# A change to a kernel

A Trainium2 kernel in raw Bass. Each change is traced through the code before it is run; then its result is given, and at the end why.

## The inputs

From the reference program:

~~~python
kernel_name = 'mk_rec_standalone_d1_rec_124048'
_drawn_inputs = setup_inputs
def setup_inputs(seed: int = 0):
    np.random.seed(seed)
    _w = jnp.asarray
    def _rec_inputs():
        import jax
        import jax.numpy as jnp
        _rk = jax.random.key(seed)
        r_inputs = -0.0002422 + 0.999987 * jax.random.normal(jax.random.fold_in(_rk, 1), (16384, 50, 64), jnp.float32)
        r_domain_ids = jax.random.randint(jax.random.fold_in(_rk, 2), (16384,), 1, 9, jnp.int32)
        return r_inputs, r_domain_ids
    r_inputs, r_domain_ids = _rec_inputs()
    def _L0_rec_setup():
        import jax, jax.numpy as jnp
        import numpy as np
        B, F, E, H, D = (8192, 50, 64, 2, 8)
        HD = E // H
        EPS = 1e-06
        key = jax.random.key(seed)
        ks = jax.random.split(key, 8)
        std = 0.05
        inputs = jax.random.normal(ks[0], (B, F, E), jnp.float32)
        domain_ids = jax.random.randint(ks[1], (B,), 1, D + 1)
        W_Query_domains = jax.random.normal(ks[2], (D, E, E), jnp.float32) * std
        W_key = jax.random.normal(ks[3], (E, E), jnp.float32) * std
        W_Value = jax.random.normal(ks[4], (E, E), jnp.float32) * std
        W_Res = jax.random.normal(ks[5], (E, E), jnp.float32) * std
        ln_scale = jax.random.normal(ks[6], (D, E), jnp.float32) * std
        ln_bias = jax.random.normal(ks[7], (D, E), jnp.float32) * std
        return dict(inputs=inputs, domain_ids=domain_ids, W_Query_domains=W_Query_domains, W_key=W_key, W_Value=W_Value, W_Res=W_Res, ln_scale=ln_scale, ln_bias=ln_bias)
    _L0_rec_all = _L0_rec_setup()
    _L0_rec_in = {k: v for k, v in _L0_rec_all.items() if k in ('W_Query_domains', 'W_key', 'W_Value', 'W_Res', 'ln_scale', 'ln_bias', )}
    del _L0_rec_all
    return {
        "r_inputs": r_inputs,
        "r_domain_ids": r_domain_ids,
        "L0_rec_W_Query_domains": _L0_rec_in["W_Query_domains"],
        "L0_rec_W_key": _L0_rec_in["W_key"],
        "L0_rec_W_Value": _L0_rec_in["W_Value"],
        "L0_rec_W_Res": _L0_rec_in["W_Res"],
        "L0_rec_ln_scale": _L0_rec_in["ln_scale"],
        "L0_rec_ln_bias": _L0_rec_in["ln_bias"],
    }
def setup_inputs(seed=0):
    import zlib
    import numpy as np
    out = dict(_drawn_inputs(seed))
    spreads = {}
    factors = {}
    for name, (base, spread) in spreads.items():
        noise = np.random.default_rng([zlib.crc32(name.encode()), seed]).standard_normal(out[name].shape)
        drawn = base * np.exp(spread * noise) if base else spread * noise
        out[name] = jnp.asarray(drawn.astype(out[name].dtype))
    for name, factor in factors.items():
        out[name] = (out[name] * factor).astype(out[name].dtype)
    return out
~~~

## The kernel

This version passes the check below. Parts that the changes do not touch are left out, as marked.

~~~python
from contextlib import ExitStack
import concourse.bass as bass
from concourse import mybir
ALU = mybir.AluOpType
ACT = mybir.ActivationFunctionType
F32 = mybir.dt.float32
I32 = mybir.dt.int32
AX_X = mybir.AxisListType.X
F, E, H, D = 50, 64, 2, 8
HD = E // H
EPS = 1e-6
P = 128
PC = 5
GS = 2 * PC
U = 5
ITS = 5
NP = PC * U * ITS
SB = 2 * NP
FI = F // ITS
TOK = 2 * F
W = PC * TOK
HW_ = W // 2
PIECE = FI * E
RING = 2 * NP
ROUND = float(3 << 22)
LUMPS = [(0, 4), (4, 3), (7, 3)]
BUF3 = [0, 1, 2, 0, 1]
AGO3 = [2, 2, 5, 3, 3]
OHB = 4
GQ = 4
def windows_to_spans(windows):
    edges = sorted({e for w in windows.values() for e in w})
    for lo, hi in zip(edges, edges[1:]):
        on = {n for n, (a, b) in windows.items() if a <= lo and hi <= b}
        if on:
            yield lo, hi, on
def over(eng, windows, body):
    for lo, hi, on in windows_to_spans(windows):
        if hi - lo == 1:
            body(lo, on)
        else:
            with eng.Fori(lo, hi) as t:
                body(t, on)
def ge(eng, sem, value):
    if isinstance(value, int) and value <= 0:
        return
    eng.wait_ge(sem, value)
def build(nc, x, ids, w_q, w_k, w_v, w_res, ln_scale, ln_bias, out):
    B = x.shape[0]
    C = B // P
    NBLK = -(-(B + D * (GS - 1)) // SB)
    SLOTS = NBLK * SB
    NG = SLOTS // GS
    NI = NBLK * ITS
    a_tab = nc.dram_tensor("a_scratch", [D, P, 2 * P], F32, kind="Internal").ap()
    gb_tab = nc.dram_tensor("gb_scratch", [D, 2 * E], F32, kind="Internal").ap()
    x_rows = x.rearrange("b (q f) e -> (b q) (f e)", q=ITS)
    out_rows = out.rearrange("b (q f) e -> (b q) (f e)", q=ITS)
    with ExitStack() as ctx:
        def sb(name, shape, dt=F32):
            return ctx.enter_context(nc.sbuf_tensor(name, shape, dt))
        def sem(name):
            return ctx.enter_context(nc.semaphore(name))
        ps_t, ps_s, ps_pt, ps_v, ps_av, ps_rt, ps_xt, ps_bk = (
            ctx.enter_context(nc.psum_tensor(n, [P, 512], F32))
            for n in ("ps_t", "ps_s", "ps_pt", "ps_v", "ps_av", "ps_rt", "ps_xt", "ps_bk"))
        a_banks = [(ps_av, ps_rt), (ps_xt, ps_bk)]
        ident = sb("ident", [P, P])
        perm_id = sb("perm_id", [P, P])
        wv = sb("wv", [P, E])
        wres = sb("wres", [P, P])
        vmask = sb("vmask", [P, 2])
        mhalf = sb("mhalf", [P, 2 * FI])
        idx_tab = sb("idx_tab", [P, NI * 2], I32)
        dom_tab = sb("dom_tab", [P, NBLK], I32)
        gdom = sb("gdom", [1, NG], I32)
        xin = sb("xin", [P, 2, FI, E])
        xint = sb("xint", [P, FI, 2, E])
        xt = sb("xt", [P, F, RING])
        xbd = sb("xbd", [P, 3, PC, 2, F])
        a_sb = sb("a_sb", [P, U, 2 * P])
        t_sb = sb("t_sb", [P, 3, PC, H, F])
        e_sb = sb("e_sb", [P, U, W])
        pt_sb = sb("pt_sb", [P, 3, W])
        vbd = sb("vbd", [P, U, PC, H, 2, HD])
        rt_sb = sb("rt_sb", [P, U, F, PC])
        yt = sb("yt", [P, F, RING])
        yst = sb("yst", [P, FI, NP])
        r_sb = sb("r_sb", [P, 2, FI, E])
        c_sb = sb("c_sb", [P, 2, FI, E])
        sq_sb = sb("sq_sb", [P, 2, FI, E])
        n_sb = sb("n_sb", [P, 2, FI, E])
        o_sb = sb("o_sb", [P, 2, FI, E])
        gb_sb = sb("gb_sb", [P, 2, E])
        mx = sb("mx", [P, U, 2 * PC])
        sm = sb("sm", [P, U, 2 * PC])
        rc = sb("rc", [P, U, 2 * PC])
        lsum = sb("lsum", [P, 2 * FI])
        lmean = sb("lmean", [P, 2 * FI])
        lsq = sb("lsq", [P, 2 * FI])
        lvar = sb("lvar", [P, 2 * FI])
        rstd = sb("rstd", [P, 2 * FI])
# ... lines 103 to 107 left out
        def scratch(n, parts=P):
            at[0] += n
            assert at[0] <= F * RING
            return ytf[0:parts, at[0] - n:at[0]]
# ... lines 112 to 137 left out
        xtf = xt[:, :, :].rearrange("p f r -> p (f r)")
# ... lines 139 to 141 left out
        o0 = 3 * NG
        wq_in = xtf[0:E, o0:o0 + D * E].rearrange("p (d o) -> p d o", d=D)
        wqt = xtf[0:E, o0 + D * E:o0 + 2 * D * E].rearrange("p (d o) -> p d o", d=D)
        wk_in = xtf[0:E, o0 + 2 * D * E:o0 + 2 * D * E + E]
        wkt = xtf[0:E, o0 + 2 * D * E + E:o0 + 2 * D * E + 2 * E]
        o0 += 2 * D * E + 2 * E
        a_st = xtf[:, o0:o0 + D * 2 * P].rearrange("p (d n) -> p d n", d=D)
        assert o0 + D * 2 * P <= F * RING
        names = """ids_in w_in wk_in_s wvr_in gb_in_s gb_done samp oh_done perm_mm pool_c
            dve_c act_c cnt_ps wt_ps a_ps a_wr setup_pool setup_dve setup_act
            x_in y_in o_out g_in
            t_mm s_mm rt_mm v_mm pt_mm av_mm xt_mm bk_mm
            t_ev rt_ev v_ev e_exp pt_ev xt_ev bk_ev sq_done
            xc_done xbd_done max_done sub_done sum_done rc_done y_add lsum_done lmean_done c_done lsq_done
            lvar_done n_done e_norm rstd_done x_idx_done o_idx_done g_idx_done pool_go gam_done o_done""".split()
        S = {n: sem(n) for n in names}
        a_in = [sem(f"a_in{u}") for u in range(U)]
        block = ctx.enter_context(nc.Block())
        XT, A_LOAD, FRONT, LAG = (0, NI), (4, NI + 4), (5, NI + 5), (6, NI + 6)
        YST, BK, LN, OUT = (10, NI + 10), (11, NI + 11), (12, NI + 12), (13, NI + 13)
        def lagged(on, u, lag):
            return ("lag" if u < lag else "front") in on
        def chunk(t, u, lag=0):
            return (t - 5) * U + (u - lag)
        @block.sync
        def _(sp):
            sp.dma_start(ids_i, ids.rearrange("(p c) -> p c", p=P)).then_inc(S["ids_in"], 16)
            sp.dma_start(wq_in, w_q.rearrange("d e o -> e d o")).then_inc(S["w_in"], 16)
            sp.dma_start(wk_in, w_k).then_inc(S["wk_in_s"], 16)
            sp.wait_ge(S["setup_pool"], 1)
            for s in range(2):
                sp.dma_start(wv[s * E:(s + 1) * E, :], w_v).then_inc(S["wvr_in"], 16)
                for h in range(H):
                    c0 = h * E + s * HD
                    sp.dma_start(wres[s * E:(s + 1) * E, c0:c0 + HD],
                                 w_res[:, h * HD:(h + 1) * HD]).then_inc(S["wvr_in"], 16)
            sp.dma_start(gb_sb[0:D, 0, :], ln_scale).then_inc(S["gb_in_s"], 16)
            sp.dma_start(gb_sb[0:D, 1, :], ln_bias).then_inc(S["gb_in_s"], 16)
            sp.wait_ge(S["gb_in_s"], 32)
            sp.dma_start(gb_tab, gb_sb[0:D, :, :].rearrange("d a e -> d (a e)")).then_inc(S["gb_done"], 16)
            sp.wait_ge(S["setup_act"], 1)
            sp.dma_start(a_tab.rearrange("d p n -> p d n"), a_st).then_inc(S["a_wr"], 16)
            sp.wait_ge(S["a_wr"], 16)
            sp.wait_ge(S["gb_done"], 16)
            sp.wait_ge(S["setup_dve"], 1)
            def body(t, on):
                for u in range(U):
                    if "a" in on:
                        c = (t - 4) * U + u
                        if "a_wait" in on:
                            sp.wait_ge(S["t_mm"], c - U + 1)
                        d = sp.value_load(gdom[0:1, bass.ds(c, 1)], min_val=0, max_val=D - 1)
                        sp.dma_start(a_sb[:, u, :], a_tab[bass.ds(d, 1), :, :].rearrange("a p n -> p (a n)")
                                     ).then_inc(a_in[u], 16)
                    if u == U - 1 and "yst" in on:
                        j = t - 10
                        sp.wait_ge(S["y_add"], NI * U if "late" in on else (t - 5) * U)
                        if "yst_wait" in on:
                            sp.wait_ge(S["bk_mm"], j * 3)
                        sp.dma_start(yst[:, :, :], yt[:, bass.ds(j % ITS * FI, FI),
                                                      bass.ds(j // ITS % 2 * NP, NP)]).then_inc(S["y_in"], 16)
            over(sp, {"first": (0, 1), "a": A_LOAD, "a_wait": (5, NI + 4), "yst_wait": (11, NI + 10), "yst": YST, "late": (NI + 5, NI + 10)}, body)
        @block.gpsimd
        def _(pool):
            n = [0]
            def link(ins):
                n[0] += 1
                ins.then_inc(S["pool_c"], 1)
                pool.wait_ge(S["pool_c"], n[0])
            link(nc.gpsimd.memset(wres[:, :], 0.0))
            nc.gpsimd.memset(xbd[:, :, :, :, :], 0.0).then_inc(S["setup_pool"], 1)
            link(nc.gpsimd.memset(ident[:, :], 0.0))
            link(nc.gpsimd.affine_select(out=ident[:, :], in_=ident[:, :], compare_op=ALU.not_equal, fill=1.0,
# ... lines 215 to 228 left out
            link(nc.gpsimd.memset(mhalf[:, :], -0.5))
            link(nc.gpsimd.memset(xin[:, :, :, :], 0.0))
            link(nc.gpsimd.memset(o_sb[:, :, :, :], 0.0))
            nc.gpsimd.memset(a_st, 0.0).then_inc(S["setup_pool"], 1)
            pool.wait_ge(S["setup_dve"], 2)
            def gather_x(t):
                nc.gpsimd.tensor_copy(x_idx[:, :], idx_tab[:, bass.ds(t * 2, 2)]).then_inc(S["x_idx_done"], 1)
                pool.wait_ge(S["x_idx_done"], t + 1)
                pool.sem_inc(S["pool_go"], 1)
                for s in range(2):
                    pool.indirect_dma_start(
                        xin[:, s, :, :].rearrange("p f e -> p (f e)"), None, x_rows,
                        bass.IndirectOffsetOnAxis(x_idx[:, s:s + 1], 0),
                        bounds_check=B * ITS - 1, oob_is_err=False).then_inc(S["x_in"], 16)
# ... lines 243 to 248 left out
            def body(t, on):
                if "x0" in on:
                    gather_x(0)
                for u in range(U):
                    if lagged(on, u, 2):
                        c, b = chunk(t, u, 2), (u - 2) % U
                        pool.wait_ge(S["rc_done"], c + 1)
                        v = e_sb[0:TOK, b, :].rearrange("p (g j) -> p g j", j=F)
                        r = rc[0:TOK, b, :].rearrange("p (g a) -> p g a", a=1).to_broadcast([TOK, 2 * PC, F])
                        nc.gpsimd.tensor_tensor(v, v, r, ALU.mult).then_inc(S["e_norm"], 1)
                    if "out" in on and u < GQ:
                        k = t - 13
                        g = 2 * FI // GQ
                        nv, ov = (a[0:NP, :, :, :].rearrange("p s f e -> p (s f) e")[:, u * g:(u + 1) * g, :]
                                  for a in (n_sb, o_sb))
                        if u == 0:
                            pool.wait_ge(S["n_done"], k + 1)
                            pool.wait_ge(S["g_in"], (k + 1) * 16)
                        gam, bet = (gb_sb[0:NP, a:a + 1, :].to_broadcast([NP, g, E]) for a in (0, 1))
                        nc.gpsimd.tensor_tensor(nv, nv, gam, ALU.mult).then_inc(S["gam_done"], 1)
                        if u == 0:
                            ge(pool, S["o_out"], k * 32)
                        pool.wait_ge(S["gam_done"], k * GQ + u + 1)
                        nc.gpsimd.tensor_tensor(ov, nv, bet, ALU.add).then_inc(S["o_done"], 1)
                        if u == GQ - 1:
                            nc.gpsimd.tensor_copy(o_idx[:, :], idx_tab[:, bass.ds(k * 2, 2)]
                                                  ).then_inc(S["o_idx_done"], 1)
                            pool.wait_ge(S["o_idx_done"], k + 1)
                            pool.wait_ge(S["o_done"], (k + 1) * GQ)
                            pool.sem_inc(S["pool_go"], 1)
                            for s in range(2):
                                pool.indirect_dma_start(
                                    out_rows, bass.IndirectOffsetOnAxis(o_idx[:, s:s + 1], 0),
                                    o_sb[:, s, :, :].rearrange("p f e -> p (f e)"), None,
                                    bounds_check=B * ITS - 1, oob_is_err=False).then_inc(S["o_out"], 16)
                    if u == 2 and "ln" in on:
                        k = t - 12
                        pool.wait_ge(S["lvar_done"], k + 1)
                        nc.gpsimd.tensor_tensor(rstd[0:NP, :], lvar[0:NP, :], mhalf[0:NP, :], ALU.pow
                                                ).then_inc(S["rstd_done"], 1)
                    if u == 1 and "x" in on:
                        pool.wait_ge(S["xc_done"], t + 1)
                        gather_x(t + 1)
                    if u == U - 1 and "gb" in on:
                        gather_gb(t - 12)
# ... lines 294 to 297 left out
        def _(dve):
            n = [0]
            def link(ins):
                n[0] += 1
                ins.then_inc(S["dve_c"], 1)
                dve.wait_ge(S["dve_c"], n[0])
# ... lines 304 to 351 left out
            def domains(k, a, b, parts):
                src = None
                for d in range(D - 1):
                    dst = (a, b)[d % 2]
                    if d == 0:
                        link(nc.vector.tensor_scalar(dst, k, gend[0:parts, 0:1], None, ALU.is_ge))
                    else:
                        link(nc.vector.scalar_tensor_tensor(out=dst, in0=k, scalar=gend[0:parts, d:d + 1], in1=src,
                                                            op0=ALU.is_ge, op1=ALU.add))
                    src = dst
                return src
            g = domains(ghk, gd1, gd2, 1)
            nc.vector.tensor_copy(gdom[:, :], g).then_inc(S["setup_dve"], 1)
            link(nc.vector.tensor_scalar(pdiv, pcol, 1.0 / PC, -0.5 + 0.5 / PC, ALU.mult, ALU.add))
            link(nc.vector.tensor_scalar(pcol, pdiv, ROUND, None, ALU.add))
            link(nc.vector.tensor_scalar(pdiv, pcol, ROUND, None, ALU.subtract))
# ... lines 368 to 380 left out
            for q in range(ITS):
                link(nc.vector.tensor_scalar(tab[:, :, q, :], pm_f.rearrange("p (n s) -> p n s", s=2), float(ITS),
                                             float(q), ALU.mult, ALU.add))
            nc.vector.tensor_copy(idx_tab[:, :], pm5).then_inc(S["setup_dve"], 1)
            def body(t, on):
                k = t - 12
                for u in range(U):
                    if lagged(on, u, 5):
                        c, b = chunk(t, u, 5), u
                        dve.wait_ge(S["av_mm"], c + 1)
                        dve.wait_ge(S["rt_ev"], c + 1)
# ... lines 392 to 394 left out
                        for h in range(H):
                            r = slice(h * E, (h + 1) * E)
                            av = ps_av[r, 0:W].rearrange("p (q a i) -> p a i q", q=PC, a=H)[:, h, :, :]
                            last = nc.vector.tensor_tensor(yt[r, :, bass.ds(off, PC)], av, rt_sb[r, b, :, :], ALU.add)
                        last.then_inc(S["y_add"], 1)
                    if "front" in on:
                        c, b = chunk(t, u), BUF3[u]
                        if u == 0 and "xt_on" in on:
                            dve.wait_ge(S["xt_ev"], t * 3)
                        ge(dve, S["s_mm"], c - AGO3[u] + 1)
                        ge(dve, S["v_mm"], c - AGO3[u] + 1)
                        off = c % (U * ITS * 2) * PC
                        for s in range(2):
                            r = slice(s * E, (s + 1) * E)
                            last = nc.vector.tensor_copy(xbd[r, b, :, s, :].rearrange("p q f -> p f q"),
                                                         xt[r, :, bass.ds(off, PC)])
                        last.then_inc(S["xbd_done"], 1)
                    if lagged(on, u, 2):
                        c, b = chunk(t, u, 2), (u - 2) % U
                        dve.wait_ge(S["e_exp"], c + 1)
                        ge(dve, S["rc_done"], c - 4)
                        nc.vector.tensor_reduce(out=sm[0:TOK, b, :], in_=e_sb[0:TOK, b, :].rearrange(
                            "p (g j) -> p g j", j=F), axis=AX_X, op=ALU.add).then_inc(S["sum_done"], 1)
                    sv = ps_s[0:TOK, 0:W].rearrange("p (g j) -> p g j", j=F)
# ... lines 419 to 424 left out
                    if lagged(on, u, 2):
                        c, b = chunk(t, u, 2), (u - 2) % U
                        dve.wait_ge(S["sum_done"], c + 1)
                        ge(dve, S["e_norm"], c - 4)
                        nc.vector.reciprocal(rc[0:TOK, b, :], sm[0:TOK, b, :]).then_inc(S["rc_done"], 1)
                    if lagged(on, u, 1):
                        c, b = chunk(t, u, 1), (u - 1) % U
                        dve.wait_ge(S["max_done"], c + 1)
# ... lines 433 to 436 left out
                    if "ln" in on:
                        rv, cv, qv, nv = (a[0:NP, :, :, :].rearrange("p s f e -> p (s f) e")
                                          for a in (r_sb, c_sb, sq_sb, n_sb))
                        def wide(a):
                            return a[0:NP, :].rearrange("p (g a) -> p g a", a=1).to_broadcast([NP, 2 * FI, E])
                        if u == 0:
                            dve.wait_ge(S["bk_ev"], (k + 1) * 3)
                            nc.vector.tensor_reduce(out=lsum[0:NP, :], in_=rv, axis=AX_X, op=ALU.add
                                                    ).then_inc(S["lsum_done"], 1)
                            dve.wait_ge(S["lsum_done"], k + 1)
                            nc.vector.tensor_scalar(lmean[0:NP, :], lsum[0:NP, :], 1.0 / E, None, ALU.mult
                                                    ).then_inc(S["lmean_done"], 1)
                        if u == 1:
                            dve.wait_ge(S["lmean_done"], k + 1)
                            nc.vector.tensor_tensor(cv, rv, wide(lmean), ALU.subtract).then_inc(S["c_done"], 1)
                        if u == 2:
                            dve.wait_ge(S["sq_done"], k + 1)
                            nc.vector.tensor_reduce(out=lsq[0:NP, :], in_=qv, axis=AX_X, op=ALU.add
                                                    ).then_inc(S["lsq_done"], 1)
                            dve.wait_ge(S["lsq_done"], k + 1)
                            nc.vector.tensor_scalar(lvar[0:NP, :], lsq[0:NP, :], 1.0 / E, EPS, ALU.mult, ALU.add
                                                    ).then_inc(S["lvar_done"], 1)
                        if u == 4:
                            dve.wait_ge(S["rstd_done"], k + 1)
# ... lines 461 to 464 left out
        def _(act):
# ... lines 466 to 470 left out
            for d in range(D):
                act.wait_ge(S["a_ps"], d + 1)
                for s in range(2):
                    for h in range(H):
                        r = slice(s * E, (s + 1) * E)
                        last = nc.scalar.activation(a_st[r, d, h * P + s * E:h * P + (s + 1) * E],
                                                    a_banks[d % 2][h][r, 0:E], ACT.Copy)
                last.then_inc(S["act_c"], 1) if d < D - 1 else last.then_inc(S["setup_act"], 1)
            def body(t, on):
                j = t - 11
                for u in range(U):
                    if lagged(on, u, 4):
                        c, b = chunk(t, u, 4), BUF3[(u - 4) % U]
                        act.wait_ge(S["pt_mm"], c + 1)
                        ge(act, S["av_mm"], c - AGO3[(u - 4) % U] + 1)
# ... lines 486 to 509 left out
                    if "xt" in on and 1 <= u <= 3:
                        f0, nf = LUMPS[u - 1]
                        act.wait_ge(S["xt_mm"], t * 3 + u)
                        if "lag" in on and u == 1:
                            act.wait_ge(S["t_mm"], (t - 5) * U)
                            act.wait_ge(S["rt_mm"], (t - 5) * U)
                            act.wait_ge(S["xbd_done"], (t - 5) * U)
                        nc.scalar.activation(
                            xt[:, bass.ds(t % ITS * FI + f0, nf), bass.ds(t // ITS % 2 * NP, NP)],
# ... lines 519 to 526 left out
                            r_sb[0:NP, :, f0:f0 + nf, :],
                            ps_bk[0:NP, 0:nf * P].rearrange("p (f s e) -> p s f e", f=nf, s=2),
                            ACT.Relu).then_inc(S["bk_ev"], 1)
                    if lagged(on, u, 1):
                        c, b = chunk(t, u, 1), (u - 1) % U
                        act.wait_ge(S["sub_done"], c + 1)
                        nc.scalar.activation(e_sb[0:TOK, b, :], e_sb[0:TOK, b, :], ACT.Exp).then_inc(S["e_exp"], 1)
                    if "xt" in on and u == 0:
                        act.wait_ge(S["x_in"], (t + 1) * 32)
                        ge(act, S["xt_mm"], t * 3)
                        nc.scalar.activation(xint[0:NP, :, :, :].rearrange("p f s e -> p s f e"), xin[0:NP, :, :, :],
                                             ACT.Copy).then_inc(S["xc_done"], 1)
                    if "ln" in on and u == 1:
                        k = t - 12
                        act.wait_ge(S["c_done"], k + 1)
                        ge(act, S["lsq_done"], k)
                        nc.scalar.activation(sq_sb[0:NP, :, :, :].rearrange("p s f e -> p (s f e)"),
                                             c_sb[0:NP, :, :, :].rearrange("p s f e -> p (s f e)"), ACT.Square
                                             ).then_inc(S["sq_done"], 1)
            over(act, {"first": (0, 1), "seventh": (6, 7), "xt": XT, "front": FRONT, "lag": LAG, "bk": BK, "ln": LN}, body)
        @block.tensor
        def _(pe):
            pe.wait_ge(S["setup_pool"], 2)
            pe.wait_ge(S["samp"], 1)
            nc.tensor.matmul(ps_s[:, 0:D], upper, tot, start=True, stop=True)
            nc.tensor.matmul(ps_s[:, D:2 * D], ones[:, 0:P], tot, start=True, stop=True).then_inc(S["cnt_ps"], 1)
# ... lines 553 to 566 left out
            nc.tensor.transpose(ps_pt[0:E, 0:E], wk_in, ident[0:E, 0:E]).then_inc(S["wt_ps"], 1)
            pe.wait_ge(S["act_c"], 2)
            for d in range(D):
                if d >= 2:
                    pe.wait_ge(S["act_c"], d + 1)
                for s in range(2):
                    for h in range(H):
                        r = slice(h * HD, (h + 1) * HD)
                        last = nc.tensor.matmul(a_banks[d % 2][h][s * E:(s + 1) * E, 0:E], wqt[r, d, :], wkt[r, :],
                                                start=True, stop=True)
                last.then_inc(S["a_ps"], 1)
            pe.wait_ge(S["wvr_in"], 6 * 16)
            pe.wait_ge(S["setup_act"], 1)
            pe.wait_ge(S["a_wr"], 16)
            def body(t, on):
                j = t - 11
                for u in range(U):
                    if "front" in on:
                        c = chunk(t, u)
                        if u == 0 and "xt_on" in on:
                            pe.wait_ge(S["xt_ev"], t * 3)
                        off = c % (U * ITS * 2) * PC
                        pe.wait_ge(a_in[u], (t - 4) * 16)
                        ge(pe, S["t_ev"], c)
                        for h in range(H):
                            last = nc.tensor.matmul(ps_t[:, h * HW_:(h + 1) * HW_], a_sb[:, u, h * P:(h + 1) * P],
                                                    xt[:, :, bass.ds(off, PC)].rearrange("p f q -> p q f"),
                                                    start=True, stop=True)
                        last.then_inc(S["t_mm"], 1)
                    if lagged(on, u, 1):
                        c, b = chunk(t, u, 1), BUF3[(u - 1) % U]
                        pe.wait_ge(S["t_ev"], c + 1)
                        pe.wait_ge(S["xbd_done"], c + 1)
# ... lines 600 to 611 left out
                                                    xbd[:, b, q, :, :].rearrange("p s j -> p (s j)"), wv[:, :],
                                                    start=True, stop=True)
                        last.then_inc(S["v_mm"], 1)
                    if "front" in on:
                        c = chunk(t, u)
                        ge(pe, S["rt_ev"], c)
                        nc.tensor.matmul(ps_rt[:, 0:HW_], wres[:, :], xt[:, :, bass.ds(off, PC)],
                                         start=True, stop=True).then_inc(S["rt_mm"], 1)
                    if "xt" in on and 1 <= u <= 3:
                        f0, nf = LUMPS[u - 1]
                        if u == 1:
# ... lines 623 to 653 left out
                                vbd[0:TOK, b, q, :, :, :].rearrange("p h s d -> p (h s d)"),
                                pt_sb[0:TOK, BUF3[b], q * TOK:(q + 1) * TOK], start=True, stop=True)
                        last.then_inc(S["av_mm"], 1)
            over(pe, {"first": (0, 1), "seventh": (6, 7), "xt": XT, "front": FRONT, "lag": LAG, "bk": BK, "xt_on": (0, NI + 1)}, body)
_ARGS = [("r_inputs", "x"), ("r_domain_ids", "ids"), ("L0_rec_W_Query_domains", "w_q"), ("L0_rec_W_key", "w_k"),
         ("L0_rec_W_Value", "w_v"), ("L0_rec_W_Res", "w_res"), ("L0_rec_ln_scale", "ln_scale"),
         ("L0_rec_ln_bias", "ln_bias")]
def kernel(**inputs):
# ... lines 662 to 666 left out
    for name, short in _ARGS:
        a = np.ascontiguousarray(inputs[name])
        arrays[f"in_{short}"] = a
        args[short] = nc.dram_tensor(f"in_{short}", a.shape, mybir.dt.from_np(a.dtype), kind="ExternalInput").ap()
    shape = arrays["in_x"].shape
    args["out"] = nc.dram_tensor("out_y", shape, F32, kind="ExternalOutput").ap()
# ... lines 673 to 676 left out
~~~

## The check

Each version is built for the chip and then run in the instruction-level simulator with its race detector on. The run must end, and the outputs must be finite and agree with the reference within bounds. A version can fail by a data race, a semaphore race, a deadlock, NaN or inf, wrong values, a read of memory that it has not written, or a refusal by the build. The simulator fills memory that was never written with NaN and refuses most reads of bytes that still belong to an earlier tile.

## Change 1, to the kernel above

~~~diff
--- before.py
+++ after.py
@@ -4,6 +4,7 @@
 ALU = mybir.AluOpType
 ACT = mybir.ActivationFunctionType
 F32 = mybir.dt.float32
+F32R = mybir.dt.float32r
 I32 = mybir.dt.int32
 AX_X = mybir.AxisListType.X
 F, E, H, D = 50, 64, 2, 8
@@ -26,6 +27,8 @@
 LUMPS = [(0, 4), (4, 3), (7, 3)]
 BUF3 = [0, 1, 2, 0, 1]
 AGO3 = [2, 2, 5, 3, 3]
+NB3 = [2, 2, 1]
+PARTS = [(0, 1), (1, 0), (0, 0)]
 OHB = 4
 GQ = 4
 def windows_to_spans(windows):
@@ -52,7 +55,6 @@
     SLOTS = NBLK * SB
     NG = SLOTS // GS
     NI = NBLK * ITS
-    a_tab = nc.dram_tensor("a_scratch", [D, P, 2 * P], F32, kind="Internal").ap()
     gb_tab = nc.dram_tensor("gb_scratch", [D, 2 * E], F32, kind="Internal").ap()
     x_rows = x.rearrange("b (q f) e -> (b q) (f e)", q=ITS)
     out_rows = out.rearrange("b (q f) e -> (b q) (f e)", q=ITS)
@@ -68,19 +70,22 @@
         ident = sb("ident", [P, P])
         perm_id = sb("perm_id", [P, P])
         wv = sb("wv", [P, E])
-        wres = sb("wres", [P, P])
+        a_tab = sb("a_tab", [P, D, 2, H, E], F32R)
+        wres = sb("wres", [P, 2, P], F32R)
         vmask = sb("vmask", [P, 2])
-        mhalf = sb("mhalf", [P, 2 * FI])
+        mhalf = sb("mhalf", [P, 1])
         idx_tab = sb("idx_tab", [P, NI * 2], I32)
         dom_tab = sb("dom_tab", [P, NBLK], I32)
-        gdom = sb("gdom", [1, NG], I32)
         xin = sb("xin", [P, 2, FI, E])
         xint = sb("xint", [P, FI, 2, E])
         xt = sb("xt", [P, F, RING])
         xbd = sb("xbd", [P, 3, PC, 2, F])
-        a_sb = sb("a_sb", [P, U, 2 * P])
+        xh = sb("xh", [P, F, PC], F32R)
+        xl = sb("xl", [P, F, PC], F32R)
+        a_sb = sb("a_sb", [P, 3, 2, H, 2, E], F32R)
         t_sb = sb("t_sb", [P, 3, PC, H, F])
         e_sb = sb("e_sb", [P, U, W])
+        gdom = e_sb[P - 1:P, :, :].rearrange("p u w -> p (u w)")[:, 0:NG].bitcast(I32)
         pt_sb = sb("pt_sb", [P, 3, W])
         vbd = sb("vbd", [P, U, PC, H, 2, HD])
         rt_sb = sb("rt_sb", [P, U, F, PC])
@@ -94,9 +99,7 @@
         gb_sb = sb("gb_sb", [P, 2, E])
         mx = sb("mx", [P, U, 2 * PC])
         sm = sb("sm", [P, U, 2 * PC])
-        rc = sb("rc", [P, U, 2 * PC])
         lsum = sb("lsum", [P, 2 * FI])
-        lmean = sb("lmean", [P, 2 * FI])
         lsq = sb("lsq", [P, 2 * FI])
         lvar = sb("lvar", [P, 2 * FI])
         rstd = sb("rstd", [P, 2 * FI])
@@ -145,17 +148,20 @@
         wk_in = xtf[0:E, o0 + 2 * D * E:o0 + 2 * D * E + E]
         wkt = xtf[0:E, o0 + 2 * D * E + E:o0 + 2 * D * E + 2 * E]
         o0 += 2 * D * E + 2 * E
-        a_st = xtf[:, o0:o0 + D * 2 * P].rearrange("p (d n) -> p d n", d=D)
-        assert o0 + D * 2 * P <= F * RING
-        names = """ids_in w_in wk_in_s wvr_in gb_in_s gb_done samp oh_done perm_mm pool_c
-            dve_c act_c cnt_ps wt_ps a_ps a_wr setup_pool setup_dve setup_act
+        a_f32 = xtf[:, o0:o0 + D * H * E].rearrange("p (d h e) -> p d h e", d=D, h=H)
+        o0 += D * H * E
+        wres_f32 = xtf[:, o0:o0 + P]
+        gdom_f = xtf[0:1, o0 + P:o0 + P + NG].bitcast(I32)
+        assert TOK < P and NG <= U * W and o0 + P + NG <= F * RING
+        names = """ids_in w_in wk_in_s wvr_in gb_in_s gb_done gdom_in samp oh_done perm_mm pool_c
+            dve_c act_c cnt_ps wt_ps a_ps setup_pool setup_dve setup_act
             x_in y_in o_out g_in
             t_mm s_mm rt_mm v_mm pt_mm av_mm xt_mm bk_mm
             t_ev rt_ev v_ev e_exp pt_ev xt_ev bk_ev sq_done
-            xc_done xbd_done max_done sub_done sum_done rc_done y_add lsum_done lmean_done c_done lsq_done
+            xc_done xbd_done xh_done xl_done max_done sub_done sum_done rc_done y_add lsum_done c_done lsq_done
             lvar_done n_done e_norm rstd_done x_idx_done o_idx_done g_idx_done pool_go gam_done o_done""".split()
         S = {n: sem(n) for n in names}
-        a_in = [sem(f"a_in{u}") for u in range(U)]
+        a_in = [sem(f"a_in{b}") for b in range(3)]
         block = ctx.enter_context(nc.Block())
         XT, A_LOAD, FRONT, LAG = (0, NI), (4, NI + 4), (5, NI + 5), (6, NI + 6)
         YST, BK, LN, OUT = (10, NI + 10), (11, NI + 11), (12, NI + 12), (13, NI + 13)
@@ -173,26 +179,32 @@
                 sp.dma_start(wv[s * E:(s + 1) * E, :], w_v).then_inc(S["wvr_in"], 16)
                 for h in range(H):
                     c0 = h * E + s * HD
-                    sp.dma_start(wres[s * E:(s + 1) * E, c0:c0 + HD],
+                    sp.dma_start(wres_f32[s * E:(s + 1) * E, c0:c0 + HD],
                                  w_res[:, h * HD:(h + 1) * HD]).then_inc(S["wvr_in"], 16)
             sp.dma_start(gb_sb[0:D, 0, :], ln_scale).then_inc(S["gb_in_s"], 16)
             sp.dma_start(gb_sb[0:D, 1, :], ln_bias).then_inc(S["gb_in_s"], 16)
             sp.wait_ge(S["gb_in_s"], 32)
             sp.dma_start(gb_tab, gb_sb[0:D, :, :].rearrange("d a e -> d (a e)")).then_inc(S["gb_done"], 16)
-            sp.wait_ge(S["setup_act"], 1)
-            sp.dma_start(a_tab.rearrange("d p n -> p d n"), a_st).then_inc(S["a_wr"], 16)
-            sp.wait_ge(S["a_wr"], 16)
             sp.wait_ge(S["gb_done"], 16)
             sp.wait_ge(S["setup_dve"], 1)
+            sp.dma_start(gdom, gdom_f).then_inc(S["gdom_in"], 16)
+            sp.wait_ge(S["gdom_in"], 16)
+            sp.wait_ge(S["setup_pool"], 2)
+            sp.wait_ge(S["setup_dve"], 3)
             def body(t, on):
                 for u in range(U):
                     if "a" in on:
-                        c = (t - 4) * U + u
+                        c, b = (t - 4) * U + u, BUF3[u]
                         if "a_wait" in on:
-                            sp.wait_ge(S["t_mm"], c - U + 1)
+                            sp.wait_ge(S["t_mm"], c - AGO3[u] + 1)
+                        elif u >= AGO3[u]:
+                            sp.wait_ge(S["t_mm"], u - AGO3[u] + 1)
                         d = sp.value_load(gdom[0:1, bass.ds(c, 1)], min_val=0, max_val=D - 1)
-                        sp.dma_start(a_sb[:, u, :], a_tab[bass.ds(d, 1), :, :].rearrange("a p n -> p (a n)")
-                                     ).then_inc(a_in[u], 16)
+                        for s in range(2):
+                            r = slice(s * E, (s + 1) * E)
+                            sp.dma_start(a_sb[r, b, :, :, s, :].bitcast(F32),
+                                         a_tab[r, bass.ds(d, 1), :, :, :].rearrange("p a l h e -> p (a l) h e").bitcast(F32)
+                                         ).then_inc(a_in[b], 16)
                     if u == U - 1 and "yst" in on:
                         j = t - 10
                         sp.wait_ge(S["y_add"], NI * U if "late" in on else (t - 5) * U)
@@ -208,7 +220,7 @@
                 n[0] += 1
                 ins.then_inc(S["pool_c"], 1)
                 pool.wait_ge(S["pool_c"], n[0])
-            link(nc.gpsimd.memset(wres[:, :], 0.0))
+            link(nc.gpsimd.memset(wres_f32, 0.0))
             nc.gpsimd.memset(xbd[:, :, :, :, :], 0.0).then_inc(S["setup_pool"], 1)
             link(nc.gpsimd.memset(ident[:, :], 0.0))
             link(nc.gpsimd.affine_select(out=ident[:, :], in_=ident[:, :], compare_op=ALU.not_equal, fill=1.0,
@@ -229,7 +241,7 @@
             link(nc.gpsimd.memset(mhalf[:, :], -0.5))
             link(nc.gpsimd.memset(xin[:, :, :, :], 0.0))
             link(nc.gpsimd.memset(o_sb[:, :, :, :], 0.0))
-            nc.gpsimd.memset(a_st, 0.0).then_inc(S["setup_pool"], 1)
+            nc.gpsimd.memset(a_sb[:, :, :, :, :, :].bitcast(F32), 0.0).then_inc(S["setup_pool"], 1)
             pool.wait_ge(S["setup_dve"], 2)
             def gather_x(t):
                 nc.gpsimd.tensor_copy(x_idx[:, :], idx_tab[:, bass.ds(t * 2, 2)]).then_inc(S["x_idx_done"], 1)
@@ -254,7 +266,7 @@
                         c, b = chunk(t, u, 2), (u - 2) % U
                         pool.wait_ge(S["rc_done"], c + 1)
                         v = e_sb[0:TOK, b, :].rearrange("p (g j) -> p g j", j=F)
-                        r = rc[0:TOK, b, :].rearrange("p (g a) -> p g a", a=1).to_broadcast([TOK, 2 * PC, F])
+                        r = sm[0:TOK, b, :].rearrange("p (g a) -> p g a", a=1).to_broadcast([TOK, 2 * PC, F])
                         nc.gpsimd.tensor_tensor(v, v, r, ALU.mult).then_inc(S["e_norm"], 1)
                     if "out" in on and u < GQ:
                         k = t - 13
@@ -284,7 +296,7 @@
                     if u == 2 and "ln" in on:
                         k = t - 12
                         pool.wait_ge(S["lvar_done"], k + 1)
-                        nc.gpsimd.tensor_tensor(rstd[0:NP, :], lvar[0:NP, :], mhalf[0:NP, :], ALU.pow
+                        nc.gpsimd.tensor_tensor(rstd[0:NP, :], lvar[0:NP, :], mhalf[0:NP, :].to_broadcast([NP, 2 * FI]), ALU.pow
                                                 ).then_inc(S["rstd_done"], 1)
                     if u == 1 and "x" in on:
                         pool.wait_ge(S["xc_done"], t + 1)
@@ -361,7 +373,7 @@
                     src = dst
                 return src
             g = domains(ghk, gd1, gd2, 1)
-            nc.vector.tensor_copy(gdom[:, :], g).then_inc(S["setup_dve"], 1)
+            nc.vector.tensor_copy(gdom_f, g).then_inc(S["setup_dve"], 1)
             link(nc.vector.tensor_scalar(pdiv, pcol, 1.0 / PC, -0.5 + 0.5 / PC, ALU.mult, ALU.add))
             link(nc.vector.tensor_scalar(pcol, pdiv, ROUND, None, ALU.add))
             link(nc.vector.tensor_scalar(pdiv, pcol, ROUND, None, ALU.subtract))
@@ -382,9 +394,27 @@
                 link(nc.vector.tensor_scalar(tab[:, :, q, :], pm_f.rearrange("p (n s) -> p n s", s=2), float(ITS),
                                              float(q), ALU.mult, ALU.add))
             nc.vector.tensor_copy(idx_tab[:, :], pm5).then_inc(S["setup_dve"], 1)
+            dve.wait_ge(S["setup_act"], 1)
+            link(nc.vector.tensor_tensor(a_tab[:, :, 1, :, :], a_f32, a_tab[:, :, 0, :, :].bitcast(F32), ALU.subtract))
+            nc.vector.tensor_tensor(wres[:, 1, :], wres_f32, wres[:, 0, :].bitcast(F32), ALU.subtract
+                                    ).then_inc(S["setup_dve"], 1)
             def body(t, on):
                 k = t - 12
                 for u in range(U):
+                    if "front" in on:
+                        c, b = chunk(t, u), BUF3[u]
+                        off = c % (U * ITS * 2) * PC
+                        dve.wait_ge(S["xh_done"], c + 1)
+                        ge(dve, S["s_mm"], c - AGO3[u] + 1)
+                        ge(dve, S["v_mm"], c - AGO3[u] + 1)
+                        ge(dve, S["rt_mm"], c)
+                        nc.vector.tensor_tensor(xl[:, :, :], xt[:, :, bass.ds(off, PC)], xh[:, :, :].bitcast(F32),
+                                                ALU.subtract).then_inc(S["xl_done"], 1)
+                        for s in range(2):
+                            r = slice(s * E, (s + 1) * E)
+                            last = nc.vector.tensor_copy(xbd[r, b, :, s, :].rearrange("p q f -> p f q"),
+                                                         xt[r, :, bass.ds(off, PC)])
+                        last.then_inc(S["xbd_done"], 1)
                     if lagged(on, u, 5):
                         c, b = chunk(t, u, 5), u
                         dve.wait_ge(S["av_mm"], c + 1)
@@ -397,22 +427,10 @@
                             av = ps_av[r, 0:W].rearrange("p (q a i) -> p a i q", q=PC, a=H)[:, h, :, :]
                             last = nc.vector.tensor_tensor(yt[r, :, bass.ds(off, PC)], av, rt_sb[r, b, :, :], ALU.add)
                         last.then_inc(S["y_add"], 1)
-                    if "front" in on:
-                        c, b = chunk(t, u), BUF3[u]
-                        if u == 0 and "xt_on" in on:
-                            dve.wait_ge(S["xt_ev"], t * 3)
-                        ge(dve, S["s_mm"], c - AGO3[u] + 1)
-                        ge(dve, S["v_mm"], c - AGO3[u] + 1)
-                        off = c % (U * ITS * 2) * PC
-                        for s in range(2):
-                            r = slice(s * E, (s + 1) * E)
-                            last = nc.vector.tensor_copy(xbd[r, b, :, s, :].rearrange("p q f -> p f q"),
-                                                         xt[r, :, bass.ds(off, PC)])
-                        last.then_inc(S["xbd_done"], 1)
                     if lagged(on, u, 2):
                         c, b = chunk(t, u, 2), (u - 2) % U
                         dve.wait_ge(S["e_exp"], c + 1)
-                        ge(dve, S["rc_done"], c - 4)
+                        ge(dve, S["e_norm"], c - 4)
                         nc.vector.tensor_reduce(out=sm[0:TOK, b, :], in_=e_sb[0:TOK, b, :].rearrange(
                             "p (g j) -> p g j", j=F), axis=AX_X, op=ALU.add).then_inc(S["sum_done"], 1)
                     sv = ps_s[0:TOK, 0:W].rearrange("p (g j) -> p g j", j=F)
@@ -425,8 +443,7 @@
                     if lagged(on, u, 2):
                         c, b = chunk(t, u, 2), (u - 2) % U
                         dve.wait_ge(S["sum_done"], c + 1)
-                        ge(dve, S["e_norm"], c - 4)
-                        nc.vector.reciprocal(rc[0:TOK, b, :], sm[0:TOK, b, :]).then_inc(S["rc_done"], 1)
+                        nc.vector.reciprocal(sm[0:TOK, b, :], sm[0:TOK, b, :]).then_inc(S["rc_done"], 1)
                     if lagged(on, u, 1):
                         c, b = chunk(t, u, 1), (u - 1) % U
                         dve.wait_ge(S["max_done"], c + 1)
@@ -443,18 +460,16 @@
                             dve.wait_ge(S["bk_ev"], (k + 1) * 3)
                             nc.vector.tensor_reduce(out=lsum[0:NP, :], in_=rv, axis=AX_X, op=ALU.add
                                                     ).then_inc(S["lsum_done"], 1)
+                        if u == 1:
                             dve.wait_ge(S["lsum_done"], k + 1)
-                            nc.vector.tensor_scalar(lmean[0:NP, :], lsum[0:NP, :], 1.0 / E, None, ALU.mult
-                                                    ).then_inc(S["lmean_done"], 1)
-                        if u == 1:
-                            dve.wait_ge(S["lmean_done"], k + 1)
-                            nc.vector.tensor_tensor(cv, rv, wide(lmean), ALU.subtract).then_inc(S["c_done"], 1)
+                            nc.vector.scalar_tensor_tensor(out=cv, in0=rv, scalar=float(E), in1=wide(lsum), op0=ALU.mult,
+                                                           op1=ALU.subtract).then_inc(S["c_done"], 1)
                         if u == 2:
                             dve.wait_ge(S["sq_done"], k + 1)
                             nc.vector.tensor_reduce(out=lsq[0:NP, :], in_=qv, axis=AX_X, op=ALU.add
                                                     ).then_inc(S["lsq_done"], 1)
                             dve.wait_ge(S["lsq_done"], k + 1)
-                            nc.vector.tensor_scalar(lvar[0:NP, :], lsq[0:NP, :], 1.0 / E, EPS, ALU.mult, ALU.add
+                            nc.vector.tensor_scalar(lvar[0:NP, :], lsq[0:NP, :], 1.0 / E, EPS * E * E, ALU.mult, ALU.add
                                                     ).then_inc(S["lvar_done"], 1)
                         if u == 4:
                             dve.wait_ge(S["rstd_done"], k + 1)
@@ -473,12 +488,40 @@
                 for s in range(2):
                     for h in range(H):
                         r = slice(s * E, (s + 1) * E)
-                        last = nc.scalar.activation(a_st[r, d, h * P + s * E:h * P + (s + 1) * E],
-                                                    a_banks[d % 2][h][r, 0:E], ACT.Copy)
-                last.then_inc(S["act_c"], 1) if d < D - 1 else last.then_inc(S["setup_act"], 1)
+                        last = nc.scalar.activation(a_f32[r, d, h, :], a_banks[d % 2][h][r, 0:E], ACT.Copy)
+                last.then_inc(S["act_c"], 1)
+            act.wait_ge(S["act_c"], 2 + D)
+            act.wait_ge(S["wvr_in"], 6 * 16)
+            nc.scalar.activation(a_tab[:, :, 0, :, :], a_f32, ACT.Copy)
+            nc.scalar.activation(wres[:, 0, :], wres_f32, ACT.Copy).then_inc(S["setup_act"], 1)
+            act.wait_ge(S["gdom_in"], 16)
+            act.wait_ge(S["setup_dve"], 3)
             def body(t, on):
                 j = t - 11
                 for u in range(U):
+                    if "front" in on:
+                        c = chunk(t, u)
+                        off = c % (U * ITS * 2) * PC
+                        if u == 0 and "xt_on" in on:
+                            act.wait_ge(S["xt_ev"], t * 3)
+                        ge(act, S["rt_mm"], c)
+                        nc.scalar.activation(xh[:, :, :], xt[:, :, bass.ds(off, PC)], ACT.Copy).then_inc(S["xh_done"], 1)
+                    if lagged(on, u, 2):
+                        c, b = chunk(t, u, 2), (u - 2) % U
+                        act.wait_ge(S["sub_done"], c + 1)
+                        nc.scalar.activation(e_sb[0:TOK, b, :], e_sb[0:TOK, b, :], ACT.Exp).then_inc(S["e_exp"], 1)
+                    if "xt" in on and u == 1:
+                        act.wait_ge(S["x_in"], (t + 1) * 32)
+                        ge(act, S["xt_mm"], t * 3)
+                        nc.scalar.activation(xint[0:NP, :, :, :].rearrange("p f s e -> p s f e"), xin[0:NP, :, :, :],
+                                             ACT.Copy).then_inc(S["xc_done"], 1)
+                    if "ln" in on and u == 2:
+                        k = t - 12
+                        act.wait_ge(S["c_done"], k + 1)
+                        ge(act, S["lsq_done"], k)
+                        nc.scalar.activation(sq_sb[0:NP, :, :, :].rearrange("p s f e -> p (s f e)"),
+                                             c_sb[0:NP, :, :, :].rearrange("p s f e -> p (s f e)"), ACT.Square
+                                             ).then_inc(S["sq_done"], 1)
                     if lagged(on, u, 4):
                         c, b = chunk(t, u, 4), BUF3[(u - 4) % U]
                         act.wait_ge(S["pt_mm"], c + 1)
@@ -511,8 +554,8 @@
                         f0, nf = LUMPS[u - 1]
                         act.wait_ge(S["xt_mm"], t * 3 + u)
                         if "lag" in on and u == 1:
-                            act.wait_ge(S["t_mm"], (t - 5) * U)
-                            act.wait_ge(S["rt_mm"], (t - 5) * U)
+                            act.wait_ge(S["xh_done"], (t - 5) * U)
+                            act.wait_ge(S["xl_done"], (t - 5) * U)
                             act.wait_ge(S["xbd_done"], (t - 5) * U)
                         nc.scalar.activation(
                             xt[:, bass.ds(t % ITS * FI + f0, nf), bass.ds(t // ITS % 2 * NP, NP)],
@@ -527,23 +570,7 @@
                             r_sb[0:NP, :, f0:f0 + nf, :],
                             ps_bk[0:NP, 0:nf * P].rearrange("p (f s e) -> p s f e", f=nf, s=2),
                             ACT.Relu).then_inc(S["bk_ev"], 1)
-                    if lagged(on, u, 1):
-                        c, b = chunk(t, u, 1), (u - 1) % U
-                        act.wait_ge(S["sub_done"], c + 1)
-                        nc.scalar.activation(e_sb[0:TOK, b, :], e_sb[0:TOK, b, :], ACT.Exp).then_inc(S["e_exp"], 1)
-                    if "xt" in on and u == 0:
-                        act.wait_ge(S["x_in"], (t + 1) * 32)
-                        ge(act, S["xt_mm"], t * 3)
-                        nc.scalar.activation(xint[0:NP, :, :, :].rearrange("p f s e -> p s f e"), xin[0:NP, :, :, :],
-                                             ACT.Copy).then_inc(S["xc_done"], 1)
-                    if "ln" in on and u == 1:
-                        k = t - 12
-                        act.wait_ge(S["c_done"], k + 1)
-                        ge(act, S["lsq_done"], k)
-                        nc.scalar.activation(sq_sb[0:NP, :, :, :].rearrange("p s f e -> p (s f e)"),
-                                             c_sb[0:NP, :, :, :].rearrange("p s f e -> p (s f e)"), ACT.Square
-                                             ).then_inc(S["sq_done"], 1)
-            over(act, {"first": (0, 1), "seventh": (6, 7), "xt": XT, "front": FRONT, "lag": LAG, "bk": BK, "ln": LN}, body)
+            over(act, {"first": (0, 1), "seventh": (6, 7), "xt": XT, "front": FRONT, "lag": LAG, "bk": BK, "ln": LN, "xt_on": (0, NI + 1)}, body)
         @block.tensor
         def _(pe):
             pe.wait_ge(S["setup_pool"], 2)
@@ -575,24 +602,30 @@
                         last = nc.tensor.matmul(a_banks[d % 2][h][s * E:(s + 1) * E, 0:E], wqt[r, d, :], wkt[r, :],
                                                 start=True, stop=True)
                 last.then_inc(S["a_ps"], 1)
-            pe.wait_ge(S["wvr_in"], 6 * 16)
-            pe.wait_ge(S["setup_act"], 1)
-            pe.wait_ge(S["a_wr"], 16)
+            pe.wait_ge(S["setup_dve"], 3)
             def body(t, on):
                 j = t - 11
                 for u in range(U):
                     if "front" in on:
                         c = chunk(t, u)
-                        if u == 0 and "xt_on" in on:
-                            pe.wait_ge(S["xt_ev"], t * 3)
-                        off = c % (U * ITS * 2) * PC
-                        pe.wait_ge(a_in[u], (t - 4) * 16)
+                        b = BUF3[u]
+                        pe.wait_ge(S["xh_done"], c + 1)
+                        pe.wait_ge(S["xl_done"], c + 1)
+                        pe.wait_ge(a_in[b], ((t - 5) * NB3[b] + BUF3[:u + 1].count(b)) * 32)
                         ge(pe, S["t_ev"], c)
                         for h in range(H):
-                            last = nc.tensor.matmul(ps_t[:, h * HW_:(h + 1) * HW_], a_sb[:, u, h * P:(h + 1) * P],
-                                                    xt[:, :, bass.ds(off, PC)].rearrange("p f q -> p q f"),
-                                                    start=True, stop=True)
+                            for i, (al, xp) in enumerate(PARTS):
+                                last = nc.tensor.matmul(ps_t[:, h * HW_:(h + 1) * HW_],
+                                                        a_sb[:, b, al, h, :, :].rearrange("p s e -> p (s e)"),
+                                                        (xh, xl)[xp][:, :, :].rearrange("p f q -> p q f"),
+                                                        start=i == 0, stop=i == len(PARTS) - 1)
                         last.then_inc(S["t_mm"], 1)
+                        ge(pe, S["rt_ev"], c)
+                        for i, (al, xp) in enumerate(PARTS):
+                            last = nc.tensor.matmul(ps_rt[:, 0:HW_], wres[:, al, :],
+                                                    (xh, xl)[xp][:, :, :].rearrange("p f q -> p (f q)"),
+                                                    start=i == 0, stop=i == len(PARTS) - 1)
+                        last.then_inc(S["rt_mm"], 1)
                     if lagged(on, u, 1):
                         c, b = chunk(t, u, 1), BUF3[(u - 1) % U]
                         pe.wait_ge(S["t_ev"], c + 1)
@@ -612,11 +645,6 @@
                                                     xbd[:, b, q, :, :].rearrange("p s j -> p (s j)"), wv[:, :],
                                                     start=True, stop=True)
                         last.then_inc(S["v_mm"], 1)
-                    if "front" in on:
-                        c = chunk(t, u)
-                        ge(pe, S["rt_ev"], c)
-                        nc.tensor.matmul(ps_rt[:, 0:HW_], wres[:, :], xt[:, :, bass.ds(off, PC)],
-                                         start=True, stop=True).then_inc(S["rt_mm"], 1)
                     if "xt" in on and 1 <= u <= 3:
                         f0, nf = LUMPS[u - 1]
                         if u == 1:
@@ -654,7 +682,7 @@
                                 vbd[0:TOK, b, q, :, :, :].rearrange("p h s d -> p (h s d)"),
                                 pt_sb[0:TOK, BUF3[b], q * TOK:(q + 1) * TOK], start=True, stop=True)
                         last.then_inc(S["av_mm"], 1)
-            over(pe, {"first": (0, 1), "seventh": (6, 7), "xt": XT, "front": FRONT, "lag": LAG, "bk": BK, "xt_on": (0, NI + 1)}, body)
+            over(pe, {"first": (0, 1), "seventh": (6, 7), "xt": XT, "front": FRONT, "lag": LAG, "bk": BK}, body)
 _ARGS = [("r_inputs", "x"), ("r_domain_ids", "ids"), ("L0_rec_W_Query_domains", "w_q"), ("L0_rec_W_key", "w_k"),
          ("L0_rec_W_Value", "w_v"), ("L0_rec_W_Res", "w_res"), ("L0_rec_ln_scale", "ln_scale"),
          ("L0_rec_ln_bias", "ln_bias")]
~~~

### Trace

1. The diff, in its order.
- Constants: F32R, NB3 and PARTS added; the DRAM a_tab goes.
- Tiles: SBUF a_tab, wres [P,2,P], mhalf [P,1], xh, xl and a_sb with 3 buffers are new or reshaped; gdom becomes a view of e_sb row 127; rc and lmean go.
- Setup views in xt: a_f32, wres_f32, gdom_f. Semaphores: gdom_in, xh_done and xl_done in, a_wr and lmean_done out, a_in has 3.
- SP: copies gdom, then loads A as two SBUF-to-SBUF DMAs per chunk.
- Pool: memsets wres_f32 and a_sb; e_norm reads sm; mhalf is broadcast.
- DVE: low parts; front moved ahead of y_add, with xl; reciprocal in place; layer norm scaled by E.
- ACT: high parts, xh, exp at lag 2, xint at u=1, square at u=2.
- PE: three-part matmuls into ps_t and ps_rt, rt moved ahead of the lag-1 work.

2. Space. NBLK = ceil(16456/250) = 66, NI = 330, NG = 1650. Bytes per partition: ident, perm_id, wv 1280; a_tab 8192; wres 1024; vmask, mhalf 12; idx_tab, dom_tab 2904; xin, xint 10240; xt 50000; xbd 6000; xh, xl 2000; a_sb 6144; t_sb 6000; e_sb 10000; pt_sb 6000; vbd 12800; rt_sb 5000; yt 50000; yst 5000; the five LN tiles 25600; gb_sb 512; mx, sm 400; lsum, lsq, lvar, rstd 320. The sum is 209428. Against about 208 KiB, about 3,400 remain for padding and the tiles in lines 103 to 107, which are left out. Those names appear to be small index tiles. No refusal follows from the printed lines.

3. Setup views. o0 = 4950+1024+128 = 6102; a_f32 ends at 7126, wres_f32 at 7254, gdom_f at 8904, below 12500. Could zeros be missing in wres_f32? The pool link waits for that memset before setup_pool 1, and SP waits for setup_pool 1 before filling the blocks. All of a_f32 is written: both s halves, every d and h.

4. Setup counts. ACT's first two act_c increments are implied by PE's `pe.wait_ge(S["act_c"], 2)`; eight more give 10, matching `2 + D`. wvr_in receives 2*(1+2) = 6 DMAs, or 96. ACT then writes the high parts. DVE waits for setup_act 1, makes a_tab[...,1] under link, and its wres[:,1] brings setup_dve to 3 after gdom_f (1) and idx_tab (2). PE waits for 3, which carries wvr_in for wv and the evacuation of a_banks. SP waits for 3 and for setup_pool 2, so both a_tab and the zeros of a_sb precede its first load. ACT waits for gdom_in and setup_dve 3 before xt is overwritten, so the three staging views have been consumed. None of these waits points back at a loop.

5. gdom lives at row 127 of e_sb. The loop's printed uses stop at row 99, and 1650 <= 2500. The copy in is I32 to I32, and SP waits gdom_in 16 before value_load. The bytes are written under that view.

6. A loads. Source [64,(1*2),2,64], destination a_sb[r,b,:,:,s,:] = [64,2,2,64]; shapes agree and partitions come from dim 0. Both sides are bitcast to F32, so no cast is asked of an HWDGE queue, which the Trainium skill's DMA page forbids. Off-diagonal blocks stay zero.
At t=4, u=0,1,2 load freely; u=3 waits t_mm 1, u=4 waits t_mm 2. PE at t=5 waits a_in[0] 32, a_in[1] 32, a_in[2] 32, then a_in[0] 64 and a_in[1] 64. Does SP's block at t=4 starve PE? No, PE produces t_mm 1 with only the first load. At t=6, u=0: c=10 in SP's own numbering, which is (t-4)*5; it waits t_mm 9, so chunk 8 (u=3, buffer 0) is finished. PE's wait for chunk 10 at t=7 is (2*2+1)*32 = 160: five loads of buffer 0. The last tick has a_in[0] at 330*2*32 = 21120. Each load follows the matmul that waited for the previous full count, so two loads of different chunks never share a count in flight.

7. xh and xl. ACT waits rt_mm >= c before xh for chunk c; DVE waits xh_done c+1 and rt_mm >= c before xl; PE waits for both. Can ACT overwrite xh while DVE still reads chunk c-1? rt_mm reaching c means PE had passed xl_done c, so that read is over. xt is read only by ACT and DVE now. ACT's overwrite waits xl_done and xbd_done at (t-5)*5; at t=10 that is 25, exactly the chunks of half 0 being rewritten. DVE inherits xt_ev through xh_done.

8. Cycles. Slot c: ACT needs rt from PE slot c-1; DVE needs xh(c), s_mm and v_mm of older chunks; PE needs xl(c). DVE at AGO 2 wants s_mm of c-2, already required by its own lag-1 work in slot c-1. v_mm(c-2) comes from PE slot c-1. Exp(c-2) on ACT wants sub_done from DVE slot c-1, and DVE reduces c-2 later in slot c. That is acyclic, and at t=335 the lag window still covers u=0,1.
PE's rt(c) now stands before s_mm(c-1) and v_mm(c-1), and waits rt_ev for c-1. Whether ACT evacuates rt ahead of v for that chunk stands in lines 486 to 509, left out; the printed lines show no cycle.

9. xint moved to u=1. PE waits for it in u=1 too, after work that needs only ACT's earlier slots, and ACT issues xint before its xt_mm t*3+1 wait. Pool gathers t+1 after xc_done. Square at u=2 wants c_done from DVE u=1, and DVE u=2 consumes it. Both remain forward.

10. Statistics. sm: reduce waits e_norm c-4, so chunk c-5's pool read is done; reciprocal waits sum_done; pool waits rc_done. lsum: its wait moved to u=1 ahead of its reader. Values: cv = 64*(r-mean), lsq/64 = 4096*var, plus EPS*4096, so c times rstd is unchanged. mhalf's [125,1] broadcast to 20 supplies -0.5.

11. Matmuls. hi*lo, lo*hi, hi*hi with start only at i=0 and stop at the last; h=0 finishes before h=1 starts in the ps_t bank, so clearing bits loses nothing. The output is 250 columns. Both operands are F32R. The dropped lo*lo term is tiny. The rt output order is f q, as before. Whether the builder objects to F32 memset or DMA bytes under an F32R view the Trainium skill does not say.

12. Weighing. The riskiest new access is ACT's rewrite of the single-buffered xh, closed by `ge(act, S["rt_mm"], c)` together with PE's xl_done wait. Remaining doubts are the hidden ACT order around rt_ev and the builder's float32r rules. No printed line yields a fault, so the forecast is a pass.

Verdict before the run: it passes the check (chance of passing: 77 in 100).

### Result

The version passed the check.

## Why change 1 passed

A near version failed with a data race:

~~~text
RaceCondition: Single-core race (core 0)
WRITE(xt) without proper synchronization with prior op READ(xt) that updates gdom_in to 16, but this WRITE only waited on gdom_in >= 0. The prior op is SDMA packets on HWDGE queue of SP (qSPDynamicHW) engines 0,1,2,3,4,5,6,7,8,9,10,11,12,13,14 (#12 on engine 0).
Prior Instruction I-68 :  SP DMACopy wait:S[setup_dve]>=1 out=[dt.int32@e_sb_set+317500:[[2500, 1], [110, 15], [1, 110]]] in=[dt.int32@xt_set+7254:[[12500, 1], [110, 15], [1, 110]]] queue=qSPDynamicHW mode=Copy oob_is_err=True cce_op=AluOpType.bypass single_packet=False ant_dge_precooked=False  update:S[gdom_in]+=16
[cut]
~~~

From that version to this one (the hunks that bear on the fault; 2 others are left out):

~~~diff
--- before.py
+++ after.py
@@ -500,4 +495,5 @@
             nc.scalar.activation(a_tab[:, :, 0, :, :], a_f32, ACT.Copy)
             nc.scalar.activation(wres[:, 0, :], wres_f32, ACT.Copy).then_inc(S["setup_act"], 1)
+            act.wait_ge(S["gdom_in"], 16)
             act.wait_ge(S["setup_dve"], 3)
             def body(t, on):
~~~

The easiest place to break is the new staging of `gdom`. `gdom_f` lies in `xt` at row 0, elements 7254 to 8903. SP reads it with `sp.dma_start(gdom, gdom_f)`, and the main loop later overwrites those bytes through ACT's `xt` evacuation. Features 20 to 29 are written at t=2, and feature 29 starts at element 7250, so t=2 is the first write that overlaps.

In this version ACT runs `act.wait_ge(S["gdom_in"], 16)` before its loop, so the read has finished before any such write.

The near version lacks that line. Its message names the pair's first half, a DMA reading `xt_set+7254` that updates `gdom_in`. The second is a WRITE of `xt` that waited only on `gdom_in >= 0`. The message as printed does not name the writer; it is likely ACT's evacuation. ACT's other wait, `setup_dve` 3, proves nothing about this DMA: DVE never waits on `gdom_in`.

The deciding rule comes from the message and agrees with the Trainium skill's DMA page: only the full completion count shows that a DMA is finished. The DVE reordering in change 1 does not order this pair. In the passing kernel before the change, DVE wrote `gdom` directly. The DMA that read `a_st` from `xt` (elements 6102 to 8149) was covered by PE's `pe.wait_ge(S["a_wr"], 16)`, which this change removes together with that DMA.

On a chip. No chip run of this version is shown, and a pass in the simulator leaves that open.

The trace in hindsight. Step 4 decided it: it closes the staging views with ACT's wait on `gdom_in`, the line the near version lacks. Step 12 ranks the `xh` rewrite as riskiest instead.

Step 9 is false where it says "work that needs only ACT's earlier slots": PE's front at u=1 waits `xh_done` c+1, from ACT's same slot. There is still no cycle, because ACT's `xh` at u=1 waits only for `rt_mm` c, which comes from PE's previous slot.

The sum 209428, the offsets and the `a_in` counts recount correctly. The pass settles step 2's padding doubt, step 8's hidden `rt_ev` order and step 11's float32r doubt as far as the build and simulator go. Steps 2, 8 and 9 rested partly on left-out lines.

To carry over. When a change puts setup data into a buffer that the main loop later overwrites and adds a DMA reading it, check that the overwriting engine waits for that DMA's full completion count, directly or through another engine's wait.
